# A change to a kernel

A Trainium2 kernel in raw Bass. Each change is traced through the code before it is run; then its result is given, and at the end why.

## The inputs

The reference program's inputs, by name, type and shape:

~~~text
x: float32 [16, 512, 128]
adj: float32 [512, 512]
L0_gnn_Wg0: float32 [128, 128]
L0_gnn_bg0: float32 [128]
L0_gnn_Wg1: float32 [128, 128]
L0_gnn_bg1: float32 [128]
L0_gnn_Wih: float32 [4, 512, 128]
L0_gnn_Whh: float32 [4, 512, 128]
L0_gnn_bih: float32 [4, 512]
L0_gnn_bhh: float32 [4, 512]
L1_gnn_W1: float32 [128, 128]
L1_gnn_b1: float32 [128]
L1_gnn_W2: float32 [128, 128]
L1_gnn_b2: float32 [128]
~~~

## The kernel

This version passes the check below. Parts that the changes do not touch are left out, as marked.

~~~python
from contextlib import ExitStack
import concourse.bass as bass
from concourse import mybir
ALU = mybir.AluOpType
ACT = mybir.ActivationFunctionType
F32 = mybir.dt.float32
U32 = mybir.dt.uint32
I32 = mybir.dt.int32
AX = mybir.AxisListType
P = 128
N = 512
NT = N // P
LS = 16
B = 16
D = 128
GROUPS = B // NT
LB = N // LS
SWEEPS = 36
STEPS = N - 2
ROUNDS = 3
ROOT_STEPS = 10
ROOT_LINKS = 14
PRODS = 20
LEVELS = [32, 64, 128, 256, 512]
def lstm_shape(p):
    nb = (1, 2, 2, 4)[p - 1]
    return nb, N // p, nb * (N // p), B // nb // 2
def program(nc, x, adj, wg0, bg0, wg1, bg1, wih, whh, bih, bhh, w1, b1, w2, b2, out):
    with ExitStack() as ctx:
        def sb(name, shape, dt=F32):
            return ctx.enter_context(nc.sbuf_tensor(name, shape, dt))
        def sem(name):
            return ctx.enter_context(nc.semaphore(name))
        bank = [ctx.enter_context(nc.psum_tensor(f"bank{i}", [P, N], F32)) for i in range(8)]
        lap = sb("lap", [P, NT, N])
        ident = sb("ident", [P, P])
        ones = sb("ones", [P, N])
# ... lines 38 to 41 left out
        sel = sb("sel", [P, P])
        kp1 = sb("kp1", [P, 1])
        arow = sb("arow", [P, N])
# ... lines 45 to 47 left out
        tail = sb("tail", [P, N])
# ... lines 49 to 51 left out
        junk = sb("junk", [P, N])
# ... lines 53 to 56 left out
        sc = sb("sc", [P, 32])
# ... lines 58 to 81 left out
        dval = nc.dram_tensor("dval", (N,), F32, kind="Internal").ap()
# ... lines 83 to 95 left out
        dve_link = sem("dve_link")
        pre_ops = sem("pre_ops"); pre_prods = sem("pre_prods"); sqrt_in = sem("sqrt_in"); sqrt_out = sem("sqrt_out")
        sel_ready = sem("sel_ready"); row_ready = sem("row_ready"); norm_in = sem("norm_in"); norm_out = sem("norm_out")
        v_ready = sem("v_ready"); vcol_ready = sem("vcol_ready"); vc_ready = sem("vc_ready"); p_ready = sem("p_ready")
        w_ready = sem("w_ready"); wcol_ready = sem("wcol_ready"); trail_ready = sem("trail_ready"); s_out = sem("s_out")
        block = ctx.enter_context(nc.Block())
        @block.sync
        def _(sp):
# ... lines 104 to 116 left out
            sp.wait_ge(leaf_rows, 1)
            sp.dma_start(ld[:], junk[0:1, :]).then_inc(leaf_in, 16)
            sp.dma_start(le[:], off_row[0:1, :]).then_inc(leaf_in, 16)
            sp.wait_ge(leaves_done, 2)
# ... lines 121 to 128 left out
            with sp.Fori(0, GROUPS) as i:
                sp.wait_ge(b_done, i + 1)
                for t in range(NT):
                    sp.dma_start(out[bass.ds(4 * i, 4), t * P:(t + 1) * P, :].rearrange("b p d -> p b d"), xs[:, bass.ds(4 * i, 4), t, :]).then_inc(s_out, 16)
            sp.wait_ge(s_out, 16 * NT * GROUPS)
        @block.gpsimd
        def _(pool):
            pool.memset(ident[:], 0.0).then_inc(s_pool, 1)
            pool.memset(ones[:], 1.0).then_inc(s_const, 1)
            pool.iota(iotai[:], pattern=[[1, N]], base=0, channel_multiplier=0).then_inc(s_const, 1)
            pool.iota(pidxi[:], pattern=[[1, 1]], base=0, channel_multiplier=1).then_inc(s_const, 1)
            pool.wait_ge(s_pool, 1)
            pool.affine_select(out=ident[:], in_=ident[:], compare_op=ALU.not_equal, fill=1.0, base=0,
                               pattern=[[-1, P]], channel_multiplier=1).then_inc(s_const, 1)
            n = [0]
            def link(ins):
                n[0] += 1
                ins.then_inc(pool_link, 1)
                pool.wait_ge(pool_link, n[0])
# ... lines 148 to 160 left out
            with pool.Fori(0, SWEEPS // 2) as w:
                L = 2 * 2 * (LS - 1)
                m = [0]
                def lk(ins):
                    m[0] += 1
                    ins.then_inc(pool_link, 1)
                    pool.wait_ge(pool_link, w * L + (base + m[0]))
                for h in range(2):
                    pool.wait_ge(rot_ready, w * 2 + (h + 2))
                    for i in range(LS - 2, -1, -1):
# ... lines 171 to 176 left out
                        pool.tensor_tensor(lz[:, i + 1, :], zt[:, 2, :], zt[:, 0, :], ALU.add)
                        lk(pool.tensor_tensor(lz[:, i, :], zt[:, 3, :], zt[:, 1, :], ALU.subtract))
                    pool.nop().then_inc(rot_used, 1)
            assert m[0] == L
# ... lines 181 to 183 left out
        def _(act):
# ... lines 185 to 190 left out
                act.activation(adj_t[:, t, :], bank[4 + t][:], ACT.Copy).then_inc(wt_sb, 1)
            act.wait_ge(s_x, 16)
            with act.Fori(0, GROUPS) as i:
                for j in range(NT):
                    act.activation(ga[:, j, :], xs[:, bass.ds(4 * i + j, 1), :, :].rearrange("p b t d -> p (b t d)"), ACT.Copy).then_inc(staged, 1)
                for j in range(NT):
                    act.wait_ge(xt_ps, 4 * i + (j + 1))
                    act.activation(dif[:, j, :], bank[j][:], ACT.Copy).then_inc(xt_sb, 1)
                for j in range(NT):
                    act.wait_ge(h1_ps, 4 * i + (j + 1))
                    act.activation(gb[:, j, :], bank[j][:], ACT.Relu).then_inc(h1_sb, 1)
                for j in range(NT):
                    act.wait_ge(h2_ps, 4 * i + (j + 1))
                    act.activation(hid[:, bass.ds(4 * i + j, 1), :].rearrange("p b n -> p (b n)"), bank[j][:], ACT.Relu).then_inc(h2_sb, 1)
            act.wait_ge(y_sb, B + 1)
            done = 0
            for p in range(1, 5):
                nb, nw, cols_, its = lstm_shape(p)
                with act.Fori(0, its) as i:
                    for t in range(p):
                        for h in range(2):
                            act.wait_ge(gates_ps, i * (2 * p) + (done + 2 * t + h + 1))
                            for q in range(4):
                                if q == 1 and t == 0:
                                    continue
                                m = act.activation(gact[h][:, q, 0:cols_], bank[4 * h + q][:, 0:cols_], ACT.Tanh if q == 2 else ACT.Sigmoid,
                                                   bias=bcol[:, 0, p - 1, q:q + 1])
                            m.then_inc(gates_sb, 1)
                        for h in range(2):
                            act.wait_ge(cell_ready, i * (2 * p) + (done + 2 * t + h + 1))
                            act.activation(gact[h][:, 2, 0:cols_], cell[:, h, 0:cols_], ACT.Tanh).then_inc(tanh_ready, 1)
                    act.wait_ge(state_ready, i * (2 * p) + (done + 2 * p))
                done += its * 2 * p
            act.wait_ge(state_ready, done)
            with act.Fori(0, GROUPS) as i:
                for j in range(NT):
                    act.activation(ga[:, j, :], hid[:, bass.ds(4 * i + j, 1), :].rearrange("p b n -> p (b n)"), ACT.Copy).then_inc(back_in, 1)
                act.wait_ge(back_ps, 4 * i + 4)
            act.wait_ge(var_ready, 1)
            act.activation(stat[:, 1, :], stat[:, 0, :], ACT.Sqrt).then_inc(var_root, 1)
            act.wait_ge(sqrt_in, 1)
            act.activation(sc[:, 0:1], degrow[:, 0:1], ACT.Sqrt)
            act.activation(disrow[:], degrow[:], ACT.Sqrt).then_inc(sqrt_out, 1)
            with act.Fori(0, STEPS) as k:
                act.wait_ge(norm_in, k + 1)
                act.activation(sc[:, 3:4], sc[:, 2:3], ACT.Sqrt).then_inc(norm_out, 1)
            with act.Fori(0, SWEEPS) as w:
                R = 2 + LS - 1
                act.wait_ge(root_in, w * R + 1)
                act.activation(lq[:, 14:16], lq[:, 12:14], ACT.Sqrt).then_inc(root_out, 1)
                act.wait_ge(root_in, w * R + 2)
                act.activation(lq[:, 17:18], lq[:, 16:17], ACT.Sqrt).then_inc(root_out, 1)
                for i in range(LS - 1):
                    act.wait_ge(root_in, w * R + (3 + i))
                    act.activation(lq[:, 1:2], lq[:, 0:1], ACT.Sqrt).then_inc(root_out, 1)
            prods = sqrts = 0
            vts = [vt, vt2]
            def copy_vt(at, dst):
                act.wait_ge(dc_prods, at)
                for t in range(NT):
                    m = act.activation(dst[:, t, :], bank[4 + t][:], ACT.Copy)
                m.then_inc(vt_copied, 1)
            for lv, n in enumerate(LEVELS):
                b = lv * PRODS
                copy_vt(b + 5, vt2)
                act.wait_ge(dc_sqrt, lv * 3 + 1)
                act.activation(rows[:, 11, 0:N], rows[:, 7, 0:N], ACT.Sqrt).then_inc(dc_root, 1)
                copy_vt(b + 10, vt)
                copy_vt(b + 13, vt2)
                act.wait_ge(dc_sqrt, lv * 3 + 2)
                act.activation(cols[:, 31, :], cols[:, 30, :], ACT.Sqrt).then_inc(dc_root, 1)
                act.wait_ge(dc_sqrt, lv * 3 + 3)
                act.activation(rows[:, 11, 0:N], rows[:, 10, 0:N], ACT.Sqrt).then_inc(dc_root, 1)
                copy_vt(b + 20, vt)
            act.wait_ge(u_ready, 1)
            with act.Fori(0, GROUPS) as i:
                for j in range(NT):
                    act.activation(ga[:, j, :], xs[:, bass.ds(4 * i + j, 1), :, :].rearrange("p b t d -> p (b t d)"), ACT.Copy).then_inc(m_in, 1)
                for j in range(NT):
                    act.wait_ge(m_xt, 4 * i + (j + 1))
                    act.activation(gb[:, j, :], bank[j][:], ACT.Copy).then_inc(m_xts, 1)
                for j in range(NT):
                    act.wait_ge(m_h, 4 * i + (j + 1))
                    act.activation(lap[:, j, :], bank[j][:], ACT.Relu, bias=b1col[:]).then_inc(m_hs, 1)
                act.wait_ge(m_ys, 4 * i + 4)
            act.wait_ge(var_ready, 2)
            act.activation(stat[:, 1, :], stat[:, 0, :], ACT.Sqrt).then_inc(var_root, 1)
        @block.tensor
        def _(pe):
            pe.wait_ge(s_in, 16)
            pe.wait_ge(s_const, 4)
# ... lines 282 to 294 left out
            with pe.Fori(0, GROUPS) as i:
# ... lines 296 to 300 left out
                for j in range(NT):
                    pe.wait_ge(xt_sb, 4 * i + (j + 1))
                    for t in range(NT):
                        m = pe.matmul(bank[4 + j][:, t * D:(t + 1) * D], dif[:, j, t * P:(t + 1) * P], wg[:, 0, :], start=True, stop=True)
                    m.then_inc(y_ps, 1)
                for j in range(NT):
# ... lines 307 to 310 left out
                for j in range(NT):
                    pe.wait_ge(h1_sb, 4 * i + (j + 1))
                    for t in range(NT):
                        m = pe.matmul(bank[4 + j][:, t * D:(t + 1) * D], gb[:, j, t * P:(t + 1) * P], wg[:, 1, :], start=True, stop=True)
                    m.then_inc(z_ps, 1)
                for j in range(NT):
# ... lines 317 to 322 left out
            for p in range(1, 5):
# ... lines 324 to 326 left out
                with pe.Fori(0, its) as i:
                    for t in range(p):
                        for h in range(2):
                            if t:
                                pe.wait_ge(state_ready, i * (2 * p) + (done + 2 * (t - 1) + h + 1))
                            xt = hid[:, bass.ds(i * (2 * nb) + h * nb, nb), t:t + (nw - 1) * p + 1:p]
                            for q in range(4):
                                if q == 1 and t == 0:
                                    continue
                                m = pe.matmul(bank[4 * h + q][:, 0:cols_], wih_t[:, p - 1, q * P:(q + 1) * P], xt, start=True, stop=(t == 0))
                                if t:
                                    m = pe.matmul(bank[4 * h + q][:, 0:cols_], whh_t[:, p - 1, q * P:(q + 1) * P], state[:, h, 0:cols_],
                                                  start=False, stop=True)
                            m.then_inc(gates_ps, 1)
                    pe.wait_ge(gates_sb, i * (2 * p) + (done + 2 * p))
# ... lines 342 to 349 left out
            for t in range(NT):
                pe.matmul(bank[0][:], ones[:, 0:P], lap[:, t, :], start=(t == 0), stop=(t == NT - 1))
            pe.wait_ge(pre_ops, 1)
            for t in range(NT):
                m = pe.matmul(bank[1][:, t * P:(t + 1) * P], ones[:, 0:P], wide[:, t, :], start=True, stop=True)
            m.then_inc(pre_prods, 1)
            pe.wait_ge(pre_ops, 2)
# ... lines 357 to 359 left out
            m.then_inc(pre_prods, 1)
            pe.wait_ge(sel_ready, 1)
            pe.wait_ge(trail_ready, 1)
            pe.matmul(bank[5][:], sel[:], lap[:, 0, :], start=True, stop=True).then_inc(row_ready, 1)
            pe.wait_ge(w_ready, 1)
            for t in range(NT):
                m = pe.matmul(bank[4][:, t:t + 1], nwr[1][0:1, t * P:(t + 1) * P], ones[0:1, 0:1], start=True, stop=True)
            m.then_inc(wcol_ready, 1)
            def reflect(k, h, ob, tile):
                c0 = ob * P
                pe.wait_ge(v_ready, k + 1)
                for t in range(ob, NT):
                    m = pe.matmul(bank[6][:, t:t + 1], vr[h][0:1, t * P:(t + 1) * P], ones[0:1, 0:1], start=True, stop=True)
                m.then_inc(vcol_ready, 1)
# ... lines 374 to 377 left out
                m.then_inc(p_ready, 1)
                pe.wait_ge(sel_ready, k + 2)
                pe.matmul(bank[5][:, c0:], sel[:], lap[:, tile, c0:], start=True, stop=True).then_inc(row_ready, 1)
                pe.wait_ge(w_ready, k + 2)
                for t in range(ob, NT):
                    m = pe.matmul(bank[4][:, t:t + 1], nwr[h][0:1, t * P:(t + 1) * P], ones[0:1, 0:1], start=True, stop=True)
# ... lines 384 to 391 left out
            for i in range(2):
                pe.wait_ge(sel_ready, STEPS + 2 + i)
                pe.wait_ge(trail_ready, STEPS + 2)
                pe.matmul(bank[5][:, N - P:], sel[:], lap[:, NT - 1, N - P:], start=True, stop=True).then_inc(row_ready, 1)
            for i in range(2):
                pe.wait_ge(mask_ops, i + 1)
                pe.matmul(bank[0][:, 0:P], eb[:], eb[:], start=True, stop=True).then_inc(mask_prods, 1)
            done = [0]
            mixed = [0]
            def spread(mask):
                done[0] += 1
                pe.wait_ge(dc_ops, done[0])
                for t in range(NT):
                    m = pe.matmul(bank[0][:, t * P:(t + 1) * P], mask, diag[:, t, :], start=True, stop=True)
                m.then_inc(dc_prods, 1)
            def move(W):
                done[0] += 1
                pe.wait_ge(dc_ops, done[0])
                wt = W // P
                for mt in range(NT):
                    g = mt // wt * wt
                    for kt in range(g, g + wt):
                        m = pe.matmul(bank[1][:, 3 * mt:3 * mt + 3], mix[:, kt, (mt - g) * P:(mt - g + 1) * P], pay[:, kt, :],
                                      start=(kt == g), stop=(kt == g + wt - 1))
                m.then_inc(dc_prods, 1)
# ... lines 417 to 429 left out
            def sums(W):
                done[0] += 1
                pe.wait_ge(dc_ops, done[0])
                wt = W // P
                for g in range(0, NT, wt):
                    for kt in range(g, g + wt):
                        m = pe.matmul(bank[0][:, g * P:g * P + W], ones[:, 0:P], dif[:, kt, 0:W],
                                      start=(kt == g), stop=(kt == g + wt - 1))
                m.then_inc(dc_prods, 1)
            for lv, n in enumerate(LEVELS):
                W = max(n, P)
# ... lines 441 to 458 left out
            def go():
                n[0] += 1
                pe.wait_ge(bt_ops, n[0])
# ... lines 462 to 468 left out
            for pb in range(NT - 1, -1, -1):
# ... lines 470 to 475 left out
                for r in range(6):
                    go()
                    pe.matmul(bank[0][:, 0:P], wide[:, 1, :], wide[:, 0, :], start=True, stop=True)
                    pe.matmul(bank[0][:, P:2 * P], wide[:, 0, :], wide[:, 1, :], start=True, stop=True).then_inc(bt_prods, 1)
                    go()
                    pe.matmul(bank[0][:, 0:P], wide[:, 0, :], wide[:, 2, :], start=True, stop=True).then_inc(bt_prods, 1)
                go()
                for t in range(pb, NT):
# ... lines 484 to 487 left out
                go()
                pe.matmul(bank[2][:], wide[:, 2, :], dif[:, 0, :], start=True, stop=True).then_inc(bt_prods, 1)
                go()
                for t in range(pb, NT):
# ... lines 492 to 527 left out
        def _(dve):
            V = nc.vector
            cnt = [0]
            def link(ins):
                cnt[0] += 1
                ins.then_inc(dve_link, 1)
                dve.wait_ge(dve_link, cnt[0])
# ... lines 535 to 549 left out
            for p in range(1, 5):
                nb, nw, cols_, its = lstm_shape(p)
                L = 2 * (p - 1)
                with dve.Fori(0, its) as i:
                    n = [0]
                    def lk(ins):
                        n[0] += 1
                        ins.then_inc(dve_link, 1)
                        dve.wait_ge(dve_link, i * L + (base + n[0]))
# ... lines 559 to 580 left out
            def normalise(G, first, ready, used):
                base = cnt[0]
                with dve.Fori(0, GROUPS) as i:
                    n = [0]
                    def lk(ins):
                        n[0] += 1
                        ins.then_inc(dve_link, 1)
                        dve.wait_ge(dve_link, i * LNL + (base + n[0]))
                    LNL = first(i, lk, n)
                    for j in range(NT):
                        lk(V.tensor_reduce(mean[:, 0:NT], G[:, j, :].rearrange("p (t d) -> p t d", d=D), AX.X, ALU.add))
                        lk(V.tensor_scalar(mean[:, NT:], mean[:, 0:NT], 1.0 / D, None, ALU.mult))
                        for t in range(NT):
                            r = G[:, j, t * D:(t + 1) * D]
                            m = V.tensor_scalar(r, r, mean[:, NT + t:NT + t + 1], None, ALU.subtract)
                        lk(m)
                        for t in range(NT):
                            r = G[:, j, t * D:(t + 1) * D]
                            m = V.tensor_tensor_reduce(junk[:, t * D:(t + 1) * D], r, r, 1.0, 0.0, ALU.mult, ALU.add,
                                                       sums_[:, NT * j + t:NT * j + t + 1])
                        lk(m)
                        V.memset(pausep[:, 0:1], 0.0)
                        V.tensor_copy(xs[:, bass.ds(4 * i + j, 1), :, :].rearrange("p b t d -> p (b t d)"), G[:, j, :])
                    lk(V.memset(pausep[:, 1:2], 0.0))
                    V.memset(pausep[:, 2:3], 0.0)
                    lk(V.tensor_copy(stat[:, 2, bass.ds(16 * i, 16)], sums_[:]))
                assert n[0] == LNL, (n[0], LNL)
                cnt[0] = base + LNL * GROUPS
                link(V.tensor_scalar(stat[:, 0, :], stat[:, 2, :], 1.0 / D, 1e-5, ALU.mult, ALU.add))
                V.memset(sc[:, 30:31], 0.0).then_inc(var_ready, 1)
                dve.wait_ge(var_root, used)
                link(V.reciprocal(stat[:, 3, :], stat[:, 1, :]))
                link(V.tensor_tensor(stat[:, 3, :], stat[:, 3, :], stat[:, 0, :], ALU.mult))
                link(V.tensor_tensor(stat[:, 3, :], stat[:, 3, :], stat[:, 1, :], ALU.add))
                link(V.tensor_scalar(stat[:, 3, :], stat[:, 3, :], 0.5, None, ALU.mult))
                link(V.reciprocal(stat[:, 3, :], stat[:, 3, :]))
                with dve.Fori(0, GROUPS) as i:
                    for j in range(NT):
                        for t in range(NT):
                            r = xs[:, bass.ds(4 * i + j, 1), t, :].rearrange("p b d -> p (b d)")
                            m = V.tensor_scalar(r, r, stat[:, 3, bass.ds(16 * i + (4 * j + t), 1)], None, ALU.mult)
                    m.then_inc(ready, 1)
            def add_hidden(i, lk, n):
                for j in range(NT):
                    dve.wait_ge(back_ps, 4 * i + (j + 1))
                    r = xs[:, bass.ds(4 * i + j, 1), :, :].rearrange("p b t d -> p (b t d)")
                    V.tensor_tensor(gb[:, j, :], r, bank[j][:], ALU.add).then_inc(back_used, 1)
                dve.wait_ge(back_used, 4 * i + 4)
                return 4 * NT + 2
# ... lines 630 to 640 left out
            for t in range(NT):
                V.tensor_reduce(c4[:, t:t + 1], lap[:, t, :], AX.X, ALU.add)
                V.tensor_tensor_reduce(junk[:, t * P:(t + 1) * P], lap[:, t, t * P:(t + 1) * P], ident[:], 1.0, 0.0, ALU.mult, ALU.add, c4[:, 4 + t:5 + t])
            link(V.memset(kp1[:], 0.0))
            link(V.tensor_tensor(c4[:, 8:12], c4[:, 0:4], c4[:, 4:8], ALU.subtract))
            for t in range(NT):
                m = V.tensor_scalar(wide[:, t, :], ident[:], c4[:, 8 + t:9 + t], None, ALU.mult)
# ... lines 648 to 650 left out
            link(V.tensor_tensor(vrow[:], vrow[:], bank[1][:], ALU.add))
            m = V.tensor_scalar(degrow[:], vrow[:], 1e-30, None, ALU.max)
            m.then_inc(sqrt_in, 1)
            dve.wait_ge(sqrt_in, 1)
            dve.wait_ge(sqrt_out, 1)
            link(V.reciprocal(junk[:], disrow[:]))
            link(V.tensor_tensor(junk[:], junk[:], degrow[:], ALU.mult))
            link(V.tensor_tensor(junk[:], junk[:], disrow[:], ALU.add))
            link(V.tensor_scalar(junk[:], junk[:], 0.5, None, ALU.mult))
            link(V.reciprocal(junk[:], junk[:]))
            link(V.scalar_tensor_tensor(disrow[:], vrow[:], 0.0, junk[:], ALU.is_gt, ALU.mult))
            for t in range(NT):
                V.tensor_tensor_reduce(junk[:, 0:P], vrow[:, t * P:(t + 1) * P], ident[:], 1.0, 0.0, ALU.mult, ALU.add, c4[:, t:t + 1])
                link(V.tensor_tensor_reduce(junk[:, P:2 * P], disrow[:, t * P:(t + 1) * P], ident[:], 1.0, 0.0, ALU.mult, ALU.add, c4[:, 12 + t:13 + t]))
            for t in range(NT):
                link(V.scalar_tensor_tensor(wide[:, t, :], ident[:], c4[:, t:t + 1], lap[:, t, t * P:(t + 1) * P], ALU.mult, ALU.subtract))
                link(V.tensor_scalar(lap[:, t, :], lap[:, t, :], -1.0, None, ALU.mult))
                link(V.tensor_copy(lap[:, t, t * P:(t + 1) * P], wide[:, t, :]))
                link(V.scalar_tensor_tensor(lap[:, t, :], lap[:, t, :], c4[:, 12 + t:13 + t], disrow[:], ALU.mult, ALU.mult))
            link(V.memset(vrow[:], 0.0))
            V.memset(kp1[:], 1.0).then_inc(pre_ops, 1)
            dve.wait_ge(pre_prods, 2)
            for t in range(NT):
                link(V.tensor_tensor(lap[:, t, :], lap[:, t, :], bank[1 + t][:], ALU.add))
            for t in range(NT):
                link(V.tensor_scalar(lap[:, t, :], lap[:, t, :], 0.5, None, ALU.mult))
            for t in range(NT):
                m = V.tensor_tensor(lap[:, t, t * P:(t + 1) * P], lap[:, t, t * P:(t + 1) * P], ident[:], ALU.subtract)
            m.then_inc(trail_ready, 1)
            dve.wait_ge(trail_ready, 1)
            V.tensor_scalar(sel[:], ones[:, 0:P], ident[:, 0:1], None, ALU.mult).then_inc(sel_ready, 1)
            V.memset(vr[1][:], 0.0)
            V.memset(vr[0][:], 0.0)
            V.memset(nwr[0][:], 0.0)
            V.memset(vc[:], 0.0)
            link(V.memset(nwr[1][:], 0.0))
            V.memset(sc[:, 31:32], 0.0).then_inc(w_ready, 1)
            dve.wait_ge(row_ready, 1)
            link(V.tensor_copy(arow[:], bank[5][:]))
            dve.wait_ge(wcol_ready, 1)
            def reflect(k, h, ob, ident_col, wait_from):
                c0 = ob * P
                v, w, ov, ow = vr[h], nwr[h], vr[1 - h], nwr[1 - h]
                first = {}
                pending = [(t, i) for i in range(2) for t in range(ob, NT)]
                def issue(ins):
                    count[0] += 1
                    ins.then_inc(dve_link, 1)
                    return count[0]
                def wait(at):
                    dve.wait_ge(dve_link, wait_from(at))
                def fill():
                    if len(pending) > 1:
                        t, i = pending.pop(0)
                        if (t, i) == (ob, 1):
                            dve.wait_ge(wcol_ready, k + 1)
                        if i:
                            wait(first[t])
                        row, col = ((ow, vc[:, 1 - h, t:t + 1]), (ov, bank[4][:, t:t + 1]))[i]
                        first[t] = issue(V.scalar_tensor_tensor(lap[:, t, c0:], row[:, c0:], col, lap[:, t, c0:], ALU.mult, ALU.add))
                a = issue(V.scalar_tensor_tensor(tail[:, c0:], iota[:, c0:], kp1[:], arow[:, c0:], ALU.is_gt, ALU.mult))
                fill()
                wait(a)
                issue(V.tensor_tensor_reduce(junk[:, c0:], tail[:, c0:], tail[:, c0:], 1.0, 1e-30, ALU.mult, ALU.add, sc[:, 1:2]))
                issue(V.tensor_copy(diag_row[:, bass.ds(k, 1)], arow[:, bass.ds(k, 1)]))
                a = issue(V.tensor_copy(sc[:, 0:1], arow[:, bass.ds(k + 1, 1)]))
                fill()
                wait(a)
                V.tensor_scalar(sc[:, 2:3], sc[:, 0:1], sc[:, 0:1], sc[:, 1:2], ALU.mult, ALU.add).then_inc(norm_in, 1)
                issue(V.tensor_scalar(sc[:, 5:6], sc[:, 0:1], 0.0, 0.5, ALU.is_ge, ALU.subtract))
                issue(V.tensor_scalar(sc[:, 6:7], sc[:, 1:2], 1e-30, None, ALU.is_gt))
                fill()
                fill()
                dve.wait_ge(norm_in, k + 1)
                dve.wait_ge(norm_out, k + 1)
                a = issue(V.reciprocal(sc[:, 4:5], sc[:, 3:4]))
                fill()
                wait(a)
                a = issue(V.tensor_scalar(sc[:, 7:8], sc[:, 4:5], sc[:, 2:3], sc[:, 3:4], ALU.mult, ALU.add))
                wait(a)
                issue(V.tensor_tensor(sc[:, 9:10], sc[:, 7:8], sc[:, 5:6], ALU.mult))
                a = issue(V.tensor_scalar(sc[:, 8:9], sc[:, 7:8], sc[:, 5:6], sc[:, 0:1], ALU.mult, ALU.add))
                wait(a)
                a = issue(V.reciprocal(sc[:, 10:11], sc[:, 8:9]))
                fill()
                wait(a)
                a = issue(V.tensor_scalar(v[:, c0:], tail[:, c0:], sc[:, 10:11], None, ALU.mult))
                wait(a)
                V.tensor_scalar(v[:, bass.ds(k + 1, 1)], ones[:, 0:1], 1.0, None, ALU.mult).then_inc(v_ready, 1)
                issue(V.reciprocal(sc[:, 11:12], sc[:, 9:10]))
                a = issue(V.tensor_tensor(sc[:, 12:13], sc[:, 8:9], sc[:, 6:7], ALU.mult))
                wait(a)
                dve.wait_ge(vcol_ready, k + 1)
                V.tensor_copy(vc[:, h, ob:], bank[6][:, ob:NT]).then_inc(vc_ready, 1)
                while len(pending) > 1:
                    fill()
                t = pending[0][0]
                if t == ob:
                    dve.wait_ge(wcol_ready, k + 1)
                wait(first[t])
                V.scalar_tensor_tensor(lap[:, t, c0:], ov[:, c0:], bank[4][:, t:t + 1], lap[:, t, c0:], ALU.mult, ALU.add).then_inc(trail_ready, 1)
                a = issue(V.tensor_tensor(sc[:, 13:14], sc[:, 12:13], sc[:, 11:12], ALU.mult))
                V.tensor_scalar(sel[:], ones[:, 0:P], ident_col, None, ALU.mult).then_inc(sel_ready, 1)
                issue(V.tensor_scalar(kp1[:], kp1[:], 1.0, None, ALU.add))
                issue(V.tensor_tensor(off_row[:, bass.ds(k, 1)], sc[:, 0:1], sc[:, 12:13], ALU.subtract))
                wait(a)
                issue(V.tensor_scalar(sc[:, 14:15], sc[:, 13:14], -1.0, None, ALU.mult))
                a = issue(V.tensor_scalar(sc[:, 15:16], sc[:, 13:14], sc[:, 13:14], 0.5, ALU.mult, ALU.mult))
                issue(V.tensor_scalar(tau_row[:, bass.ds(k, 1)], sc[:, 13:14], 1.0, None, ALU.mult))
                dve.wait_ge(vc_ready, k + 1)
                V.memset(sc[:, 29:30], 0.0)
                a = issue(V.tensor_copy(vcols[:, ob:, bass.ds(k, 1)], vc[:, h, ob:].unsqueeze(2)))
                dve.wait_ge(v_ready, k + 1)
                wait(a)
                dve.wait_ge(p_ready, k + 1)
                a = issue(V.tensor_tensor_reduce(junk[:, c0:], bank[7][:, c0:], v[:, c0:], 1.0, 0.0, ALU.mult, ALU.add, sc[:, 16:17]))
                wait(a)
                a = issue(V.tensor_scalar(tail[:, c0:], v[:, c0:], sc[:, 16:17], sc[:, 15:16], ALU.mult, ALU.mult))
                wait(a)
                V.scalar_tensor_tensor(w[:, c0:], bank[7][:, c0:], sc[:, 14:15], tail[:, c0:], ALU.mult, ALU.add).then_inc(w_ready, 1)
                dve.wait_ge(w_ready, k + 2)
                dve.wait_ge(row_ready, k + 2)
                a = issue(V.scalar_tensor_tensor(arow[:, c0:], v[:, c0:], w[:, bass.ds(k + 1, 1)], bank[5][:, c0:], ALU.mult, ALU.add))
                wait(a)
                a = issue(V.tensor_tensor(arow[:, c0:], arow[:, c0:], w[:, c0:], ALU.add))
                wait(a)
            base = cnt[0]
            for ob in range(NT):
                c0, k0, k1 = ob * P, ob * P, min((ob + 1) * P, STEPS)
                L = 24 + 2 * (NT - ob)
                with dve.Fori(k0, k1 - 2, 2) as k:
                    count = [0]
                    wait_from = lambda at: (k - k0) * L + (base + at)
                    reflect(k, 0, ob, ident[:, bass.ds(k + 1 - c0, 1)], wait_from)
                    reflect(k + 1, 1, ob, ident[:, bass.ds(k + 2 - c0, 1)], wait_from)
                assert count[0] == 2 * L, (count[0], 2 * L)
                base += L * (k1 - k0 - 2)
                count = [0]
                wait_from = lambda at: base + at
                reflect(k1 - 2, 0, ob, ident[:, P - 1:P] if ob < NT - 1 else ident[:, P - 3:P - 2], wait_from)
                reflect(k1 - 1, 1, ob, ident[:, 0:1] if ob < NT - 1 else ident[:, P - 2:P - 1], wait_from)
                base += 2 * L
            cnt[0] = base
            dve.wait_ge(wcol_ready, STEPS + 1)
            c0 = N - P
            link(V.scalar_tensor_tensor(lap[:, NT - 1, c0:], nwr[1][:, c0:], vc[:, 1, NT - 1:NT], lap[:, NT - 1, c0:], ALU.mult, ALU.add))
            link(V.scalar_tensor_tensor(lap[:, NT - 1, c0:], vr[1][:, c0:], bank[4][:, NT - 1:NT], lap[:, NT - 1, c0:], ALU.mult, ALU.add))
            V.memset(sc[:, 28:29], 0.0).then_inc(trail_ready, 1)
            last = N - 2
            V.tensor_scalar(sel[:], ones[:, 0:P], ident[:, P - 2:P - 1], None, ALU.mult).then_inc(sel_ready, 1)
            dve.wait_ge(row_ready, STEPS + 2)
            V.tensor_copy(diag_row[:, last:last + 1], bank[5][:, last:last + 1])
            V.tensor_copy(off_row[:, last:last + 1], bank[5][:, last + 1:last + 2])
            link(V.tensor_scalar(sel[:], ones[:, 0:P], ident[:, P - 1:P], None, ALU.mult))
            V.memset(junk[:, 0:1], 0.0).then_inc(sel_ready, 1)
            dve.wait_ge(row_ready, STEPS + 3)
            link(V.tensor_copy(diag_row[:, last + 1:N], bank[5][:, last + 1:N]))
            link(V.tensor_scalar(tail[:], diag_row[:], 1.0, None, ALU.add))
            V.tensor_reduce(sc[:, 0:1], tail[:], AX.X, ALU.max, apply_absolute_value=True)
            link(V.tensor_reduce(sc[:, 1:2], off_row[:], AX.X, ALU.max, apply_absolute_value=True))
            link(V.tensor_scalar(sc[:, 2:3], sc[:, 0:1], sc[:, 1:2], 1e-30, ALU.max, ALU.max))
            link(V.reciprocal(sc[:, 3:4], sc[:, 2:3]))
            V.tensor_scalar(shift[:, 0:1], sc[:, 3:4], 1.0, None, ALU.mult)
            V.tensor_scalar(shift[:, 1:2], sc[:, 3:4], -2.0, None, ALU.mult)
            V.tensor_scalar(junk[:], diag_row[:], sc[:, 3:4], None, ALU.mult)
            link(V.tensor_scalar(off_row[:], off_row[:], sc[:, 3:4], None, ALU.mult))
            link(V.tensor_scalar(tail[:], off_row[:], -1.0, None, ALU.mult))
            link(V.tensor_tensor(tail[:], tail[:], off_row[:], ALU.max))
            cuts = LB - 1
            a, b = slice(LS - 1, LS - 1 + LS * cuts, LS), slice(LS, LS + LS * (cuts - 1) + 1, LS)
            link(V.tensor_tensor(junk[:, a], junk[:, a], tail[:, a], ALU.subtract))
            link(V.tensor_tensor(junk[:, b], junk[:, b], tail[:, a], ALU.subtract))
            V.memset(sc[:, 4:5], 0.0).then_inc(leaf_rows, 1)
            for t in range(NT):
                V.tensor_scalar(gidx[:, t:t + 1], pidx[:], float(t * P), None, ALU.add)
# ... lines 826 to 830 left out
            for i in range(2):
# ... lines 832 to 838 left out
                link(V.tensor_copy(blk[:, i, :], bank[0][:, 0:P]))
                link(V.tensor_scalar(fill[:, i, :], blk[:, i, :], -1024.0, 1024.0, ALU.mult, ALU.add))
            V.memset(blk[:, 2, :], 1.0)
            dve.wait_ge(leaf_in, 32)
# ... lines 843 to 851 left out
            link(V.memset(la[:], 0.0))
            link(V.tensor_scalar(la[:, 0, :], ones[0:LB, 0:LS], flip[:, 0:1], None, ALU.mult))
            V.copy_predicated(ld[:], la[:, 0, :].bitcast(U32), lr[:, 0, :])
            link(V.copy_predicated(le[:], la[:, 0, :].bitcast(U32), lr[:, 1, :]))
# ... lines 856 to 860 left out
            M = LS - 1
            base = cnt[0]
            dve.wait_ge(rot_ready, 1)
            LPER = 54 + 10 * M
            with dve.Fori(0, SWEEPS // 2) as w:
                n = [0]
                def lk(ins):
                    n[0] += 1
                    ins.then_inc(dve_link, 1)
                    dve.wait_ge(dve_link, w * (2 * LPER) + (base + n[0]))
                R = 2 + M
                for h in range(2):
                    def root(ins, j):
                        ins.then_inc(root_in, 1)
                        dve.wait_ge(root_in, w * (2 * R) + (h * R + j))
                        dve.wait_ge(root_out, w * (2 * R) + (h * R + j))
# ... lines 877 to 879 left out
                    lk(V.tensor_scalar(la[:, 1, 0:M], la[:, 0, 0:M], -1.0, None, ALU.mult))
                    lk(V.tensor_tensor(la[:, 0, 0:M], la[:, 0, 0:M], la[:, 1, 0:M], ALU.max))
                    lk(V.tensor_scalar(la[:, 0, 0:M], la[:, 0, 0:M], 1.2e-38, None, ALU.add))
                    lk(V.tensor_tensor(la[:, 1, 0:M], le[:, 0:M], le[:, 0:M], ALU.mult))
                    lk(V.tensor_tensor(la[:, 2, 0:M], la[:, 1, 0:M], la[:, 0, 0:M], ALU.is_gt))
                    V.tensor_tensor(le[:, 0:M], le[:, 0:M], la[:, 2, 0:M], ALU.mult)
                    lk(V.tensor_tensor_scan(la[:, 3, 0:M], la[:, 2, 0:M], la[:, 2, 0:M], 0.0, ALU.max, ALU.max))
                    lk(V.tensor_tensor(la[:, 4, 0:M], la[:, 3, 0:M], la[:, 2, 0:M], ALU.subtract))
                    lk(V.tensor_tensor_scan(la[:, 5, 0:M], la[:, 4, 0:M], la[:, 4, 0:M], 0.0, ALU.max, ALU.max))
                    lk(V.tensor_tensor(la[:, 6, 0:M], la[:, 2, 0:M], la[:, 5, 0:M], ALU.is_gt))
                    lk(V.tensor_scalar(la[:, 7, 0:M], la[:, 6, 0:M], 1.0, None, ALU.mult))
                    V.tensor_tensor(la[:, 7, 1:M], la[:, 6, 1:M], la[:, 6, 0:M - 1], ALU.is_gt)
                    lk(V.tensor_scalar(la[:, 8, 0:M], la[:, 6, 0:M], 1.0, None, ALU.mult))
                    lk(V.tensor_tensor(la[:, 8, 0:M - 1], la[:, 6, 0:M - 1], la[:, 6, 1:M], ALU.is_gt))
                    lk(V.tensor_reduce(lq[:, 2:3], la[:, 6, 0:M], AX.X, ALU.add))
                    V.tensor_tensor_reduce(la[:, 9, 0:M], la[:, 7, 0:M], ld[:, 0:M], 1.0, 0.0, ALU.mult, ALU.add, lq[:, 3:4])
                    V.tensor_tensor_reduce(la[:, 10, 0:M], la[:, 7, 0:M], ld[:, 1:LS], 1.0, 0.0, ALU.mult, ALU.add, lq[:, 4:5])
# ... lines 897 to 900 left out
                    lk(V.tensor_tensor(lq[:, 9:10], lq[:, 5:6], lq[:, 8:9], ALU.add))
                    lk(V.reciprocal(lq[:, 10:11], lq[:, 9:10]))
                    lk(V.tensor_tensor(lq[:, 11:12], lq[:, 4:5], lq[:, 3:4], ALU.subtract))
                    V.tensor_scalar(lq[:, 18:19], lq[:, 11:12], flip[:, 1:2], -1.0, ALU.mult, ALU.mult)
                    lk(V.tensor_scalar(lq[:, 19:20], lq[:, 9:10], lq[:, 9:10], 4.0, ALU.mult, ALU.mult))
                    lk(V.tensor_scalar(lq[:, 11:12], lq[:, 11:12], lq[:, 10:11], 0.5, ALU.mult, ALU.mult))
                    lk(V.tensor_scalar(lq[:, 12:13], lq[:, 11:12], lq[:, 11:12], 1.0, ALU.mult, ALU.add))
                    root(V.tensor_scalar(lq[:, 13:14], lq[:, 18:19], lq[:, 18:19], lq[:, 19:20], ALU.mult, ALU.add), 1)
                    lk(V.reciprocal(lq[:, 20:22], lq[:, 14:16]))
                    lk(V.tensor_tensor(lq[:, 20:22], lq[:, 20:22], lq[:, 12:14], ALU.mult))
                    lk(V.tensor_tensor(lq[:, 20:22], lq[:, 20:22], lq[:, 14:16], ALU.add))
                    lk(V.tensor_scalar(lq[:, 20:22], lq[:, 20:22], 0.5, None, ALU.mult))
                    lk(V.tensor_tensor(lq[:, 22:23], lq[:, 3:4], lq[:, 4:5], ALU.add))
                    V.tensor_scalar(lq[:, 23:24], lq[:, 11:12], 0.0, 2.0, ALU.is_ge, ALU.mult)
                    V.tensor_scalar(lq[:, 24:25], lq[:, 18:19], 0.0, 2.0, ALU.is_ge, ALU.mult)
                    lk(V.tensor_scalar(lq[:, 25:26], lq[:, 22:23], shift[0:LB, 1:2], 2.0, ALU.is_ge, ALU.mult))
                    lk(V.tensor_scalar(lq[:, 23:26], lq[:, 23:26], -1.0, None, ALU.add))
# ... lines 918 to 1009 left out
            def ask(ins):
                asked[0] += 1
                ins.then_inc(dc_ops, 1)
                dve.wait_ge(dc_prods, asked[0])
            def spread(col, dst, fl=None):
                for t in range(NT):
                    m = V.tensor_scalar(diag[:, t, :], ident[:], cols[:, col, t:t + 1], None, ALU.mult)
                ask(m)
                if fl is None:
                    link(V.tensor_copy(dst, bank[0][:]))
                else:
                    for t in range(NT):
                        m = V.tensor_tensor(dst[:, t * P:(t + 1) * P], bank[0][:, t * P:(t + 1) * P], fl, ALU.add)
                    link(m)
            def root(ins):
                roots[0] += 1
                ins.then_inc(dc_sqrt, 1)
                dve.wait_ge(dc_root, roots[0])
            def C(i, t=None):
                return cols[:, i, :] if t is None else cols[:, i, t:t + 1]
            def Rw(i, lo=0, hi=N):
                return rows[:, i, lo:hi]
            link(V.memset(rows[:], 0.0))
            for lv, n in enumerate(LEVELS):
                W = max(n, P)
# ... lines 1035 to 1081 left out
                def carry():
                    V.tensor_copy(pay[:, :, 0:1], C(0).unsqueeze(2))
                    V.tensor_copy(pay[:, :, 1:2], C(1).unsqueeze(2))
                    ask(V.tensor_copy(pay[:, :, 2:3], C(4).unsqueeze(2)))
                    moved = bank[1][:, 0:3 * NT].rearrange("p (t c) -> p t c", c=3)
                    V.tensor_copy(C(0).unsqueeze(2), moved[:, :, 0:1])
                    V.tensor_copy(C(1).unsqueeze(2), moved[:, :, 1:2])
                    link(V.tensor_copy(C(4).unsqueeze(2), moved[:, :, 2:3]))
                    ask(V.memset(sc[:, 8:9], 0.0))
# ... lines 1091 to 1179 left out
                def secular(origin, off, res):
                    for t in range(NT):
                        m = V.tensor_scalar(mix[:, t, 0:W], Rw(2, grp[t], grp[t] + W), C(origin, t), C(off, t), ALU.subtract, ALU.subtract)
                    link(m)
                    for t in range(NT):
                        m = V.reciprocal(mix[:, t, 0:W], mix[:, t, 0:W])
                    link(m)
                    for t in range(NT):
                        m = V.tensor_tensor_reduce(dif[:, t, 0:W], mix[:, t, 0:W], Rw(3, grp[t], grp[t] + W), 1.0, 0.0, ALU.mult, ALU.add, C(res, t))
                    link(m)
# ... lines 1190 to 1214 left out
                    def lk(ins):
                        m_[0] += 1
                        ins.then_inc(dve_link, 1)
                        dve.wait_ge(dve_link, it * ROOT_LINKS + (base + m_[0]))
# ... lines 1219 to 1306 left out
            def step(ins):
                steps[0] += 1
                ins.then_inc(bt_ops, 1)
            got = [0]
            def result():
                got[0] += 1
                dve.wait_ge(bt_prods, got[0])
# ... lines 1314 to 1369 left out
INPUTS = ['x', 'adj', 'L0_gnn_Wg0', 'L0_gnn_bg0', 'L0_gnn_Wg1', 'L0_gnn_bg1', 'L0_gnn_Wih', 'L0_gnn_Whh', 'L0_gnn_bih', 'L0_gnn_bhh',
          'L1_gnn_W1', 'L1_gnn_b1', 'L1_gnn_W2', 'L1_gnn_b2']
def kernel(**inputs):
# ... lines 1373 to 1377 left out
    for name in INPUTS:
        a = np.ascontiguousarray(inputs[name])
        arrays[f"in_{name}"] = a
        args.append(nc.dram_tensor(f"in_{name}", a.shape, mybir.dt.from_np(a.dtype), kind="ExternalInput").ap())
    args.append(nc.dram_tensor("out_x", (16, 512, 128), F32, kind="ExternalOutput").ap())
# ... lines 1383 to 1386 left out
~~~

## The check

Each version is built for the chip and then run in the instruction-level simulator with its race detector on. The run must end, and the outputs must be finite and agree with the reference within bounds. A version can fail by a data race, a semaphore race, a deadlock, NaN or inf, wrong values, a read of memory that it has not written, or a refusal by the build. The simulator fills memory that was never written with NaN and refuses most reads of bytes that still belong to an earlier tile.

## Change 1, to the kernel above

~~~diff
--- before.py
+++ after.py
@@ -233,7 +233,7 @@
             act.activation(disrow[:], degrow[:], ACT.Sqrt).then_inc(sqrt_out, 1)
             with act.Fori(0, STEPS) as k:
                 act.wait_ge(norm_in, k + 1)
-                act.activation(sc[:, 3:4], sc[:, 2:3], ACT.Sqrt).then_inc(norm_out, 1)
+                act.activation(sc[:, 4:5], sc[:, 2:3], ACT.Sqrt).then_inc(norm_out, 1)
             with act.Fori(0, SWEEPS) as w:
                 R = 2 + LS - 1
                 act.wait_ge(root_in, w * R + 1)
@@ -708,38 +708,36 @@
                             wait(first[t])
                         row, col = ((ow, vc[:, 1 - h, t:t + 1]), (ov, bank[4][:, t:t + 1]))[i]
                         first[t] = issue(V.scalar_tensor_tensor(lap[:, t, c0:], row[:, c0:], col, lap[:, t, c0:], ALU.mult, ALU.add))
+                issue(V.tensor_scalar(sc[:, 3:4], arow[:, bass.ds(k + 1, 1)], arow[:, bass.ds(k + 1, 1)], 1e-30, ALU.mult, ALU.add))
+                issue(V.tensor_copy(sc[:, 0:1], arow[:, bass.ds(k + 1, 1)]))
                 a = issue(V.scalar_tensor_tensor(tail[:, c0:], iota[:, c0:], kp1[:], arow[:, c0:], ALU.is_gt, ALU.mult))
                 fill()
                 wait(a)
-                issue(V.tensor_tensor_reduce(junk[:, c0:], tail[:, c0:], tail[:, c0:], 1.0, 1e-30, ALU.mult, ALU.add, sc[:, 1:2]))
+                V.tensor_tensor_reduce(junk[:, c0:], tail[:, c0:], tail[:, c0:], 1.0, sc[:, 3:4], ALU.mult, ALU.add, sc[:, 2:3]).then_inc(norm_in, 1)
                 issue(V.tensor_copy(diag_row[:, bass.ds(k, 1)], arow[:, bass.ds(k, 1)]))
-                a = issue(V.tensor_copy(sc[:, 0:1], arow[:, bass.ds(k + 1, 1)]))
+                a = issue(V.tensor_scalar(sc[:, 5:6], sc[:, 0:1], 0.0, 0.5, ALU.is_ge, ALU.subtract))
+                issue(V.tensor_reduce(sc[:, 1:2], tail[:, c0:], AX.X, ALU.max, apply_absolute_value=True))
                 fill()
                 wait(a)
-                V.tensor_scalar(sc[:, 2:3], sc[:, 0:1], sc[:, 0:1], sc[:, 1:2], ALU.mult, ALU.add).then_inc(norm_in, 1)
-                issue(V.tensor_scalar(sc[:, 5:6], sc[:, 0:1], 0.0, 0.5, ALU.is_ge, ALU.subtract))
-                issue(V.tensor_scalar(sc[:, 6:7], sc[:, 1:2], 1e-30, None, ALU.is_gt))
+                dve.wait_ge(norm_in, k + 1)
+                issue(V.tensor_tensor(sc[:, 7:8], sc[:, 2:3], sc[:, 5:6], ALU.mult))
                 fill()
-                fill()
-                dve.wait_ge(norm_in, k + 1)
                 dve.wait_ge(norm_out, k + 1)
-                a = issue(V.reciprocal(sc[:, 4:5], sc[:, 3:4]))
+                issue(V.tensor_scalar(sc[:, 9:10], sc[:, 4:5], sc[:, 5:6], sc[:, 0:1], ALU.mult, ALU.add))
+                a = issue(V.reciprocal(sc[:, 6:7], sc[:, 4:5]))
+                wait(a)
+                issue(V.tensor_scalar(tail[:, bass.ds(k + 1, 1)], sc[:, 6:7], sc[:, 7:8], sc[:, 9:10], ALU.mult, ALU.add))
+                a = issue(V.tensor_scalar(sc[:, 8:9], sc[:, 6:7], sc[:, 7:8], sc[:, 9:10], ALU.mult, ALU.add))
+                wait(a)
+                a = issue(V.reciprocal(sc[:, 10:11], sc[:, 8:9]))
+                issue(V.tensor_scalar(sc[:, 17:18], sc[:, 1:2], 0.0, None, ALU.is_gt))
+                wait(a)
+                V.tensor_scalar(v[:, c0:], tail[:, c0:], sc[:, 10:11], None, ALU.mult).then_inc(v_ready, 1)
+                a = issue(V.tensor_tensor(sc[:, 9:10], sc[:, 8:9], sc[:, 0:1], ALU.subtract))
                 fill()
                 wait(a)
-                a = issue(V.tensor_scalar(sc[:, 7:8], sc[:, 4:5], sc[:, 2:3], sc[:, 3:4], ALU.mult, ALU.add))
-                wait(a)
-                issue(V.tensor_tensor(sc[:, 9:10], sc[:, 7:8], sc[:, 5:6], ALU.mult))
-                a = issue(V.tensor_scalar(sc[:, 8:9], sc[:, 7:8], sc[:, 5:6], sc[:, 0:1], ALU.mult, ALU.add))
-                wait(a)
-                a = issue(V.reciprocal(sc[:, 10:11], sc[:, 8:9]))
-                fill()
-                wait(a)
-                a = issue(V.tensor_scalar(v[:, c0:], tail[:, c0:], sc[:, 10:11], None, ALU.mult))
-                wait(a)
-                V.tensor_scalar(v[:, bass.ds(k + 1, 1)], ones[:, 0:1], 1.0, None, ALU.mult).then_inc(v_ready, 1)
                 issue(V.reciprocal(sc[:, 11:12], sc[:, 9:10]))
-                a = issue(V.tensor_tensor(sc[:, 12:13], sc[:, 8:9], sc[:, 6:7], ALU.mult))
-                wait(a)
+                a = issue(V.tensor_tensor(sc[:, 12:13], sc[:, 8:9], sc[:, 17:18], ALU.mult))
                 dve.wait_ge(vcol_ready, k + 1)
                 V.tensor_copy(vc[:, h, ob:], bank[6][:, ob:NT]).then_inc(vc_ready, 1)
                 while len(pending) > 1:
@@ -747,37 +745,35 @@
                 t = pending[0][0]
                 if t == ob:
                     dve.wait_ge(wcol_ready, k + 1)
-                wait(first[t])
+                wait(max(a, first[t]))
                 V.scalar_tensor_tensor(lap[:, t, c0:], ov[:, c0:], bank[4][:, t:t + 1], lap[:, t, c0:], ALU.mult, ALU.add).then_inc(trail_ready, 1)
+                V.tensor_scalar(sel[:], ones[:, 0:P], ident_col, None, ALU.mult).then_inc(sel_ready, 1)
                 a = issue(V.tensor_tensor(sc[:, 13:14], sc[:, 12:13], sc[:, 11:12], ALU.mult))
-                V.tensor_scalar(sel[:], ones[:, 0:P], ident_col, None, ALU.mult).then_inc(sel_ready, 1)
                 issue(V.tensor_scalar(kp1[:], kp1[:], 1.0, None, ALU.add))
                 issue(V.tensor_tensor(off_row[:, bass.ds(k, 1)], sc[:, 0:1], sc[:, 12:13], ALU.subtract))
                 wait(a)
                 issue(V.tensor_scalar(sc[:, 14:15], sc[:, 13:14], -1.0, None, ALU.mult))
-                a = issue(V.tensor_scalar(sc[:, 15:16], sc[:, 13:14], sc[:, 13:14], 0.5, ALU.mult, ALU.mult))
+                issue(V.tensor_scalar(sc[:, 15:16], sc[:, 13:14], sc[:, 13:14], 0.5, ALU.mult, ALU.mult))
                 issue(V.tensor_scalar(tau_row[:, bass.ds(k, 1)], sc[:, 13:14], 1.0, None, ALU.mult))
                 dve.wait_ge(vc_ready, k + 1)
                 V.memset(sc[:, 29:30], 0.0)
                 a = issue(V.tensor_copy(vcols[:, ob:, bass.ds(k, 1)], vc[:, h, ob:].unsqueeze(2)))
-                dve.wait_ge(v_ready, k + 1)
                 wait(a)
                 dve.wait_ge(p_ready, k + 1)
-                a = issue(V.tensor_tensor_reduce(junk[:, c0:], bank[7][:, c0:], v[:, c0:], 1.0, 0.0, ALU.mult, ALU.add, sc[:, 16:17]))
+                issue(V.tensor_tensor_reduce(junk[:, c0:], bank[7][:, c0:], v[:, c0:], sc[:, 15:16], 0.0, ALU.mult, ALU.add, sc[:, 16:17]))
+                a = issue(V.tensor_scalar(tail[:, c0:], bank[7][:, c0:], sc[:, 14:15], None, ALU.mult))
                 wait(a)
-                a = issue(V.tensor_scalar(tail[:, c0:], v[:, c0:], sc[:, 16:17], sc[:, 15:16], ALU.mult, ALU.mult))
+                V.scalar_tensor_tensor(w[:, c0:], v[:, c0:], sc[:, 16:17], tail[:, c0:], ALU.mult, ALU.add).then_inc(w_ready, 1)
+                issue(V.scalar_tensor_tensor(sc[:, 18:19], sc[:, 16:17], 2.0, tail[:, bass.ds(k + 1, 1)], ALU.mult, ALU.add))
+                dve.wait_ge(row_ready, k + 2)
+                a = issue(V.tensor_tensor(junk[:, c0:], tail[:, c0:], bank[5][:, c0:], ALU.add))
                 wait(a)
-                V.scalar_tensor_tensor(w[:, c0:], bank[7][:, c0:], sc[:, 14:15], tail[:, c0:], ALU.mult, ALU.add).then_inc(w_ready, 1)
-                dve.wait_ge(w_ready, k + 2)
-                dve.wait_ge(row_ready, k + 2)
-                a = issue(V.scalar_tensor_tensor(arow[:, c0:], v[:, c0:], w[:, bass.ds(k + 1, 1)], bank[5][:, c0:], ALU.mult, ALU.add))
-                wait(a)
-                a = issue(V.tensor_tensor(arow[:, c0:], arow[:, c0:], w[:, c0:], ALU.add))
+                a = issue(V.scalar_tensor_tensor(arow[:, c0:], v[:, c0:], sc[:, 18:19], junk[:, c0:], ALU.mult, ALU.add))
                 wait(a)
             base = cnt[0]
             for ob in range(NT):
                 c0, k0, k1 = ob * P, ob * P, min((ob + 1) * P, STEPS)
-                L = 24 + 2 * (NT - ob)
+                L = 27 + 2 * (NT - ob)
                 with dve.Fori(k0, k1 - 2, 2) as k:
                     count = [0]
                     wait_from = lambda at: (k - k0) * L + (base + at)
~~~

### Trace

1. Hunks.
- ACT: the Sqrt in the `STEPS` loop writes `sc[:, 4:5]`, not `sc[:, 3:4]`.
- DVE `reflect`, first half: new `sc[:, 3:4]` = a² + 1e-30 seeds the reduce, which writes `sc[:, 2:3]` and carries `norm_in`. `sc[:, 1:2]` becomes an abs-max. New `sc[:, 17:18]`, new write of `tail[:, k+1]`. `v_ready` moves onto the full write of `v`.
- Second half: `wait(max(a, first[t]))`; `sel` moves up; the DVE waits on `v_ready` and `w_ready` go; the second reduce takes `sc[:, 15:16]` as scale; new `sc[:, 18:19]`; `junk` holds `tail + bank[5]`.
- `L` goes from 24 to 27 plus `2 * (NT - ob)`.

2. Issue count. Non-fill issues in order: sc3, sc0, tail, diag_row, sc5, sc1, sc7, sc9, sc6, tail[k+1], sc8, sc10, sc17, sc9, sc11, sc12 (16); sc13, kp1, off_row, sc14, sc15, tau_row, vcols (23); reduce, tail, sc18, junk, arow (28). Fills number 2(NT−ob) − 1. The total is 27 + 2(NT−ob) = L, so the assert holds.

3. Indices for ob = 0 (L = 35): 1 sc3, 2 sc0, 3 tail, 4 fill, wait(3); reduce R1 on `norm_in`; 5 diag_row, 6 sc5, 7 sc1, 8 fill, wait(6); wait `norm_in`; 9 sc7, 10 fill; wait `norm_out`; 11 sc9, 12 sc6, wait(12); 13 tail[k+1], 14 sc8, wait(14); 15 sc10, 16 sc17, wait(15); write of `v` on `v_ready`; 17 sc9, 18 fill, wait(17); 19 sc11, 20 sc12; 21–23 fills; wait(max(20, 18)); 24 sc13, 25, 26, wait(24); 27–30, wait(30); 31 R2, 32 tail, wait(32); `w` on `w_ready`; 33 sc18, 34 junk, wait(34); 35 arow, wait(35). For k = 2, h = 0 the last wait is 2·35 + base + 35; for ob = 3 only one fill exists and L = 29.

4. Read-after-write on DVE. The Trainium skill, "VectorE: DVE Perf Modes", says that AWS's compiler treats a same-engine read-after-write as needing a semaphore. R1 reads tail and sc3 after wait(3). Issue 6 reads sc0, also after wait(3). Issue 9 reads sc2 and sc5 after the `norm_in` wait and wait(6). Issues 13 and 14 read sc6, sc7, sc9 after wait(12). Issue 16 reads sc1 (7), passed by wait(12). `v` reads tail[k+1] and sc10 after wait(15). Issue 19 reads sc9 and 20 reads sc17 after wait(17). Issue 24 reads sc11 and sc12 after the max-wait, which is at least 20. R2 reads sc15 after wait(30). Each has its wait.

5. `v` without `dve.wait_ge(v_ready, k + 1)`. Does R2 read `v` unordered? TensorE runs `pe.wait_ge(v_ready, k + 1)` and then increments `vcol_ready`; DVE passes `dve.wait_ge(vcol_ready, k + 1)` before R2. The order arrives through TensorE.

6. `w` without `dve.wait_ge(w_ready, k + 2)`. Within the step no DVE instruction reads `w` any more. The next reflect reads it as `ow` in the first fill: `pending` starts at (0, 0) for ob = 0, so issue 4 reads `row = ow` with no `wcol_ready` wait, since that wait belongs to `(ob, 1)` only. What orders it? The write of `w` increments `w_ready` alone. DVE then waits on `row_ready` k+2, which TensorE increments before `pe.wait_ge(w_ready, k + 2)`, so it carries nothing about `w`. Left are wait(34) and wait(35), on instructions issued after the write of `w`. The Trainium skill, "PSUM — Partial Sum Buffer", gives the VectorE queue as strict FIFO, and the VectorE page notes that a semaphore or one intervening DVE op removes the stale read. Issues 33, 34, 35 and 1–3 lie between, with three waits on later instructions of the same in-order queue. This closes on the in-order queue, not on a direct wait; it is the thinnest edge. For ob = 3 the same holds, and after the loop `dve.wait_ge(wcol_ready, STEPS + 1)` covers `nwr[1]`.

7. Write-after-read and write-after-write. Issue 13 writes tail[k+1], read by R1 and issue 7: covered by the `norm_in` wait and wait(12). Issue 17 rewrites sc9 after wait(14). Issue 34 writes `junk` after wait(32), past R2. Issue 32 rewrites `tail`, read by the `v` write, ordered by step 5. The next reflect's issue 3 rewrites `tail`, read by the `w` write: wait(35) lies between, as in step 6. ACT writes sc4 at step k+1 after `norm_in` k+2, issued after wait(12) of step k. R1 rewrites sc2 after `norm_out` of the previous step was passed.

8. `sel` and PSUM. `sel` is rewritten after `row_ready` k+1, passed in the previous reflect (first trip: `dve.wait_ge(row_ready, 1)`). `bank[5]` is read by 34 after `row_ready` k+2 and rewritten after `sel_ready` k+3, issued past wait(34). `bank[7]` is read after `p_ready`; its writer lies in left-out lines 374–377, downstream of `vc_ready`/`v_ready` of the next step, issued past wait(32). Each new instruction has at most one PSUM tensor input. Counts of `norm_in`, `v_ready`, `w_ready`, `sel_ready` stay one per step, so no wait is left unmet.

9. Values. With a = arow[k+1], s² = a² + 1e-30 + Σtail², r = sqrt, g = ±0.5: sc8 = s²g/r + rg + a, equal to the old sc7·g + a. sc9 = sc8 − a = ±norm. v[k+1] = sc8·(1/sc8) ≈ 1 within rounding. sc13 = τ. R2 gives sc16 = τ²/2·(p·v), provided the scale multiplies the products and the seed is added once; the old call put 1.0 and 0.0 in those slots, consistent with that. Old arow = v·w[k+1] + bank5 + w; new arow = v·(2·sc16 + tail[k+1]) + tail + bank5, and w[k+1] = sc16 + tail[k+1], so they agree. s² ≥ 1e-30 keeps r and sc8 nonzero. sc9 = sc8 − a is nonzero, since |sc8| ≈ |a| + norm. The gate changes from 1e-30 + Σtail² > 1e-30 to max > 0, differing only for nonzero tails so small that adding their squares leaves 1e-30 unchanged.

10. Written before read. sc3, sc17, sc18 are inside `[P, 32]` and written before use; sc1 is written each step. `v[:, c0:]` is zero up to k because tail is masked there.

11. Legality. The reduce now takes `[P, 1]` fp32 SBUF pointers as seed (R1) and scale (R2), one each. The Trainium skill, "DVE: scalar operands, raw-bit mode, write accounting and state across instructions", allows pointer scalars that share a dtype; whether this instruction takes them in these slots, the Trainium skill does not say. Issue 1 uses `arow[:, bass.ds(k + 1, 1)]` as input and pointer at a register offset, starting at partition 0. The printed lines show no refusal.

12. Weighing. No fault is certain. The riskiest access is the next step's first fill reading `ow`, closed only by wait(34) and the final `wait(a)` on the `arow` write, both on instructions issued after the `w` write on the in-order queue. A race report there is the main alternative, a refusal of the pointer operands the second. The version is expected to pass.

Verdict before the run: it passes the check (chance of passing: 62 in 100).

### Result

The version passed the check.

## Why change 1 passed

A near version failed with a data race:

~~~text
RaceCondition: Single-core race (core 0)
READ(sc) without proper synchronization with prior op WRITE(sc) which is DVE instruction #717, but this READ is only synchronized with DVE instructions through #716.
Prior Instruction I-3998 : DVE TensorTensor out=[dt.float32@sc_set+12:[[32, 128], [1, 1]]] in=[dt.float32@sc_set+8:[[32, 128], [1, 1]], dt.float32@sc_set+17:[[32, 128], [1, 1]]] op=AluOpType.mult  update:S[dve_link]++1
Current Instruction I-4021 : DVE TensorTensor out=[dt.float32@sc_set+13:[[32, 128], [1, 1]]] in=[dt.float32@sc_set+12:[[32, 128], [1, 1]], dt.float32@sc_set+11:[[32, 128], [1, 1]]] op=AluOpType.mult  update:S[dve_link]++1
~~~

From that version to this one:

~~~diff
--- before.py
+++ after.py
@@ -737,6 +737,6 @@
                 fill()
                 wait(a)
-                a = issue(V.reciprocal(sc[:, 11:12], sc[:, 9:10]))
-                issue(V.tensor_tensor(sc[:, 12:13], sc[:, 8:9], sc[:, 17:18], ALU.mult))
+                issue(V.reciprocal(sc[:, 11:12], sc[:, 9:10]))
+                a = issue(V.tensor_tensor(sc[:, 12:13], sc[:, 8:9], sc[:, 17:18], ALU.mult))
                 dve.wait_ge(vcol_ready, k + 1)
                 V.tensor_copy(vc[:, h, ob:], bank[6][:, ob:NT]).then_inc(vc_ready, 1)
~~~

The place most open to a break is the chain `sc[:, 11:12]`, `sc[:, 12:13]` → `sc[:, 13:14]`, because the change dropped the `wait(a)` that followed the write of `sc[:, 12:13]` in the old code. The rule for the check: a same-engine read-after-write on DVE needs a wait or an explicit drain; the Trainium skill, "VectorE: DVE Perf Modes", says that AWS's compiler treats a same-engine read-after-write as needing a semaphore. The message applies it as an order along the DVE queue: the read must be synchronized through the writer.

Here `a = issue(V.tensor_tensor(sc[:, 12:13], ...))` binds `a` to the later of the two writes, and `wait(max(a, first[t]))` waits at least that far. For ob = 0 the two writes are issues 19 and 20 and `first[3]` is 18, so the wait is on 20.

In the near version `a` was bound to `V.reciprocal(sc[:, 11:12], sc[:, 9:10])`, so the wait was max(19, 18) = 19, one short. The message shows it: I-3998 writes `sc_set+12` as DVE instruction #717, I-4021 reads it for `sc_set+13`, synchronized only through #716, the reciprocal. The `vcol_ready` wait between them does not help, since TensorE raises it after `v_ready`, which comes before both writes.

The run settles the simulator's check only; the chip is not run.

The trace in hindsight. The forecast was right. Step 4 decided it: issue 24 reads sc11 and sc12 "after the max-wait, which is at least 20", resting on step 3's recount of wait(max(20, 18)). Step 6 miscounted: only two waits, wait(34) and wait(35), lie between the write of `w` and issue 4, not three, since wait(3) comes after that fill; its conclusion still holds. Step 12 ranked the read of `ow` as the riskiest access; the near version broke at `sc[:, 12:13]` instead. The pass settles, for the simulator and build, step 6's doubt (waits on later DVE issues cover the write of `w`) and step 11's (pointer seed and scale accepted). Step 8 rested on left-out lines for the writer of `bank[7]`; step 9 assumed the meaning of the scale and seed slots.

To carry over. When a change reorders short DVE ops in raw Bass and merges or drops counted waits, number the issues by hand and check that the index waited on is at least that of the last writer of every operand the next reader takes.
